# A change to a kernel

A Trainium2 kernel in raw Bass. Each change is traced through the code before it is run; then its result is given, and at the end why.

## The inputs

The reference program's inputs, by name, type and shape:

~~~text
x: float32 [8, 112, 512]
ctx_1024: float32 [8, 375, 256]
L0_attn_wq: float32 [512, 512]
L0_attn_wk: float32 [512, 512]
L0_attn_wv: float32 [512, 512]
L0_attn_wo: float32 [512, 512]
L0_xattn_Wq: float32 [512, 2048]
L0_xattn_Wk: float32 [256, 2048]
L0_xattn_Wv: float32 [256, 2048]
L0_xattn_Wo: float32 [2048, 512]
L0_xattn_gq: float32 [128]
L0_xattn_gk: float32 [128]
L0_ffn_gate_w: float32 [8, 512]
L0_ffn_gate_bias: float32 [8]
L0_ffn_shared_gw: float32 [1408, 512]
L0_ffn_shared_dw: float32 [512, 704]
L0_ffn_up_w: float32 [8, 704, 512]
L0_ffn_down_w: float32 [8, 512, 352]
~~~

## The kernel

This version passes the check below. Parts that the changes do not touch are left out, as marked.

~~~python
from contextlib import ExitStack
import concourse.bass as bass
from concourse import mybir
F32 = mybir.dt.float32
F32R = mybir.dt.float32r
U32 = mybir.dt.uint32
ALU = mybir.AluOpType
ACT = mybir.ActivationFunctionType
AX_X = mybir.AxisListType.X
P = 128
BANK = 512
B, T, D = 8, 112, 512
TOK = B * T
DC = D // P
HALF = B // 2
HT = HALF * T
# ... lines 17 to 19 left out
SA_HEADS, SA_DH, WINDOW = 16, 32, 64
QUAD = P // SA_DH
QUADS = SA_HEADS // QUAD
SA_SCALE = float(SA_DH) ** -0.5
XA_HEADS, XA_DH = 16, 128
KV, CD = 375, 256
CC = CD // P
KT_N = 3
KT = KV // KT_N
KVP = KV + 1
PAIRS = XA_HEADS // 2
PW = 2 * XA_DH
# ... lines 32 to 37 left out
def hold(eng, sem, i, per, n):
    if isinstance(i, int) and i * per + n <= 0:
        return
    eng.wait_ge(sem, i * per + n)
# ... lines 42 to 54 left out
def three_products(pe, out, st_hi, st_lo, mv_hi, mv_lo, first, last):
    pe.matmul(out, st_hi, mv_hi, start=first, stop=False)
    pe.matmul(out, st_lo, mv_hi, start=False, stop=False)
    return pe.matmul(out, st_hi, mv_lo, start=False, stop=last)
def layer_norm_stages(nc, env, sem):
    resid, st, mv, rstd, half = env["resid"], env["ln_stats"], env["ln_mv"], env["ln_rstd"], env["neg_half"]
# ... lines 61 to 76 left out
def turn_stages(nc, env, sem, bank):
    resid, hi, lo, ident = env["resid"], env["xT_hi"], env["xT_lo"], env["ident"]
    view = bank[:, 0:DC * T].rearrange("p (c t) -> p c t", c=DC)
    def turn(pe, b):
# ... lines 81 to 83 left out
        for c in range(DC):
            mm = pe.transpose(bank[:, c * T:(c + 1) * T], resid[0:T, b, c * P:(c + 1) * P], ident[0:T, 0:T])
# ... lines 86 to 96 left out
def self_attention(nc, env, xT, x, ctxT, wvT, w_quads):
    LAG, HEAD = 4, 5
    N = QUADS * B
    resid, xT_hi, xT_lo, ident = env["resid"], env["xT_hi"], env["xT_lo"], env["ident"]
    ctx_hi, ctx_lo = env["ctx_hi"], env["ctx_lo"]
    with ExitStack() as es:
# ... lines 103 to 108 left out
        wv_raw = sb("wv_raw", [P, DC, D])
        wv_hi, wv_lo = sb("wv_hi", [P, DC, D], F32R), sb("wv_lo", [P, DC, D], F32R)
        w_raw = sb("w_raw", [P, 3, D])
        w_hi, w_lo = sb("w_hi", [P, 3, D], F32R), sb("w_lo", [P, 3, D], F32R)
        V = sb("V", [P, B, D])
# ... lines 114 to 116 left out
        probs = sb("probs", [P, 4, QUAD, T])
        probsT = sb("probsT", [P, 2, QUAD * T])
        o_nat = sb("o_nat", [P, 2, P])
        oT_hi, oT_lo = sb("oT_hi", [P, 2, T], F32R), sb("oT_lo", [P, 2, T], F32R)
        row_max, neg_max = sb("row_max", [P, 4, QUAD]), sb("neg_max", [P, 4, QUAD])
        row_sum, inv_sum = sb("row_sum", [P, 4, QUAD]), sb("inv_sum", [P, 4, QUAD])
        scores_ps = ps("scores_ps", [P, QUAD, BANK])
        probsT_ps = ps("probsT_ps", [P, BANK])
        o_ps = ps("o_ps", [P, BANK])
        y_ps = ps("y_ps", [P, BANK])
# ... lines 127 to 131 left out
        sem = {n: es.enter_context(nc.semaphore("sa_" + n)) for n in names}
# ... lines 133 to 139 left out
            hold(pool, sem["y_ready"], i, B, B * q)
# ... lines 141 to 147 left out
        def _(sp):
# ... lines 149 to 155 left out
            sp.dma_start(ctx_raw[:], ctxT[:, :, B // 2 * KV:B * KV]).then_inc(sem["ctx_loaded"], 16)
            with sp.Fori(1, QUADS) as q:
                sp.wait_ge(sem["qk_lo_done"], q)
                sp.dma_start(w_raw[:, 0:2, :], w_quads[q, :, 0:2, :]).then_inc(sem["qk_loaded"], 16)
                sp.wait_ge(sem["wo_lo_done"], q)
                sp.dma_start(w_raw[:, 2, :], w_quads[q, :, 2, :]).then_inc(sem["wo_loaded"], 16)
        @block.gpsimd
        def _(pool):
# ... lines 164 to 174 left out
            pool.tensor_copy(wv_hi[:], wv_raw[:]).then_inc(sem["wv_hi_done"], 1)
            split_qk_hi(pool, 0, 0)
            split_wo_hi(pool, 0, 0)
            for half in range(2):
# ... lines 179 to 182 left out
                pool.tensor_tensor(ctx_lo[:, :, cols], ctx_raw[:], ctx_hi[:, :, cols].bitcast(F32),
                                   ALU.subtract).then_inc(sem["ctx_lo_done"], 1)
# ... lines 185 to 191 left out
        def _(act):
            act.wait_ge(sem["xT_loaded"], 16)
            for c in range(DC):
                act.copy(xT_hi[:, c, :], xT_raw[:, c, :]).then_inc(sem["xT_hi_done"], 1)
            for b in range(B):
                act.wait_ge(sem["v_ready"], b + 1)
                act.copy(V[0:T, b, :], scores_ps[0:T, b % QUAD, :]).then_inc(sem["v_copied"], 1)
            def proj_out(i, p):
# ... lines 200 to 202 left out
                act.copy(dst[:, g * HT:(g + 1) * HT], proj_ps[:, 0:HT]).then_inc(sem["proj_copied"], 1)
            proj_out(0, 0)
            proj_out(0, 1)
            def slot(s, i):
                u = s - 4
                if u >= 0:
                    hold(act, sem["oT_ready"], i, B, u + 1)
                    hold(act, sem["y_ready"], i, B, u - 1)
                    act.copy(oT_hi[:, u % 2, :], o_ps[:, 0:T]).then_inc(sem["oT_hi_done"], 1)
                u = s - 2
                if 0 <= u < N:
                    hold(act, sem["probsT_ready"], i, B, u + 1)
                    hold(act, sem["o_ready"], i, B, u - 1)
                    act.copy(probsT[0:T, u % 2, :], probsT_ps[0:T, 0:QUAD * T]).then_inc(sem["probsT_copied"], 1)
# ... lines 217 to 220 left out
                if u < N:
                    hold(act, sem["negmax_ready"], i, B, u + 1)
                    hold(act, sem["probsT_ready"], i, B, u - 3)
                    for r in range(QUAD):
                        act.activation(probs[0:T, u % 4, r, :], masked[0:T, u % 2, r, :], ACT.Exp,
                                       bias=neg_max[0:T, u % 4, r:r + 1], scale=SA_SCALE,
                                       accum_out=row_sum[0:T, u % 4, r:r + 1]).then_inc(sem["exp_done"], 1)
            run_slots(act, slot, HEAD, LAG, QUADS)
        @block.vector
        def _(dve):
            dve.wait_ge(sem["wv_hi_done"], 1)
            dve.tensor_tensor(wv_lo[:], wv_raw[:], wv_hi[:].bitcast(F32), ALU.subtract).then_inc(sem["wv_lo_done"], 1)
            for c in range(DC):
                dve.wait_ge(sem["xT_hi_done"], c + 1)
                dve.tensor_tensor(xT_lo[:, c, :], xT_raw[:, c, :], xT_hi[:, c, :].bitcast(F32),
                                  ALU.subtract).then_inc(sem["xT_lo_done"], 1)
            def split_qk_lo(i, q):
                hold(dve, sem["qk_hi_done"], i, 1, q + 1)
                dve.tensor_tensor(w_lo[:, 0:2, :], w_raw[:, 0:2, :], w_hi[:, 0:2, :].bitcast(F32),
                                  ALU.subtract).then_inc(sem["qk_lo_done"], 1)
            def split_wo_lo(i, q):
                hold(dve, sem["wo_hi_done"], i, 1, q + 1)
                dve.tensor_tensor(w_lo[:, 2, :], w_raw[:, 2, :], w_hi[:, 2, :].bitcast(F32),
                                  ALU.subtract).then_inc(sem["wo_lo_done"], 1)
# ... lines 245 to 248 left out
            def slot(s, i):
                u = s - 4
                if u >= 0:
                    hold(dve, sem["oT_hi_done"], i, B, u + 1)
                    dve.tensor_tensor(oT_lo[:, u % 2, :], o_ps[:, 0:T], oT_hi[:, u % 2, :].bitcast(F32),
                                      ALU.subtract).then_inc(sem["oT_lo_done"], 1)
# ... lines 255 to 257 left out
                if u < N:
                    hold(dve, sem["scores_ready"], i, B, u + 1)
                    hold(dve, sem["exp_done"], i, QUAD * B, QUAD * (u - 1))
                    dve.tensor_tensor(masked[0:T, u % 2], scores_ps[0:T, :, 0:T], mask[0:T],
                                      ALU.add).then_inc(sem["masked_done"], 1)
                    hold(dve, sem["masked_done"], i, B, u + 1)
                    dve.tensor_reduce(row_max[0:T, u % 4, :], masked[0:T, u % 2], AX_X, ALU.max).then_inc(sem["max_ready"], 1)
                    hold(dve, sem["max_ready"], i, B, u + 1)
                    dve.tensor_scalar(neg_max[0:T, u % 4, :], row_max[0:T, u % 4, :], -SA_SCALE, None,
                                      ALU.mult).then_inc(sem["negmax_ready"], 1)
# ... lines 268 to 270 left out
                if 0 <= u < N:
                    hold(dve, sem["exp_done"], i, QUAD * B, QUAD * (u + 1))
                    dve.reciprocal(inv_sum[0:T, u % 4, :], row_sum[0:T, u % 4, :]).then_inc(sem["inv_ready"], 1)
                u = s - 3
                if 0 <= u < N:
                    hold(dve, sem["o_ready"], i, B, u + 1)
                    hold(dve, sem["inv_ready"], i, B, u + 1)
                    hold(dve, sem["oT_ready"], i, B, u - 1)
                    dve.tensor_tensor(o_nat[0:T, u % 2, :].rearrange("p (h d) -> p h d", h=QUAD),
                                      o_ps[0:T, 0:P].rearrange("p (h d) -> p h d", h=QUAD),
                                      inv_sum[0:T, u % 4, :].unsqueeze(2).broadcast_to([T, QUAD, SA_DH]),
                                      ALU.mult).then_inc(sem["o_scaled"], 1)
                u = s - 4
                if u >= 0:
                    hold(dve, sem["y_ready"], i, B, u + 1)
                    hold(dve, sem["y_added"], i, B, u)
                    dve.tensor_tensor(resid[0:T, u % B, :], resid[0:T, u % B, :], y_ps[0:T, :],
                                      ALU.add).then_inc(sem["y_added"], 1)
            run_slots(dve, slot, HEAD, LAG, QUADS)
        @block.tensor
        def _(pe):
            pe.wait_ge(sem["wv_lo_done"], 1)
            pe.wait_ge(sem["xT_lo_done"], DC)
            for b in range(B):
                if b >= QUAD:
                    pe.wait_ge(sem["v_copied"], b - QUAD + 1)
                cols = slice(b * T, (b + 1) * T)
                for c in range(DC):
                    mm = three_products(pe, scores_ps[0:T, b % QUAD, :], xT_hi[:, c, cols], xT_lo[:, c, cols],
                                        wv_hi[:, c, :], wv_lo[:, c, :], c == 0, c == DC - 1)
                mm.then_inc(sem["v_ready"], 1)
            def project(i, p):
                hold(pe, sem["qk_lo_done"], i, 1, p // 4 + 1)
                hold(pe, sem["proj_copied"], i, 4, p)
                g = p // 2 % 2
                for c in range(DC):
                    w = slice(c * P, (c + 1) * P)
                    mm = three_products(pe, proj_ps[:, 0:HT], w_hi[:, p % 2, w], w_lo[:, p % 2, w],
                                        xT_hi[:, c, g * HT:(g + 1) * HT], xT_lo[:, c, g * HT:(g + 1) * HT],
                                        c == 0, c == DC - 1)
                mm.then_inc(sem["proj_ready"], 1)
            project(0, 0)
            project(0, 1)
            pe.wait_ge(sem["v_copied"], B)
            pe.wait_ge(sem["consts_set"], 7)
            def slot(s, i):
# ... lines 317 to 321 left out
                if u < N:
                    hold(pe, sem["proj_copied"], i, 4, 4 * (u // B) + 2 * (u % B // HALF) + 2)
                    hold(pe, sem["masked_done"], i, B, u)
                    cols = slice(u % B * T, (u % B + 1) * T)
                    for r in range(QUAD):
                        rows = slice(r * SA_DH, (r + 1) * SA_DH)
                        mm = pe.matmul(scores_ps[0:T, r, 0:T], qT[rows, cols], kT[rows, cols], start=True, stop=True)
                    mm.then_inc(sem["scores_ready"], 1)
                u = s - 2
                if 0 <= u < N:
                    hold(pe, sem["exp_done"], i, QUAD * B, QUAD * (u + 1))
                    hold(pe, sem["probsT_copied"], i, B, u)
                    for r in range(QUAD):
                        mm = pe.transpose(probsT_ps[0:T, r * T:(r + 1) * T], probs[0:T, u % 4, r, :], ident[0:T, 0:T])
                    mm.then_inc(sem["probsT_ready"], 1)
                p = proj_in(s)
                if p is not None:
                    project(i, p)
                u = s - 3
                if 0 <= u < N:
                    hold(pe, sem["probsT_copied"], i, B, u + 1)
                    hold(pe, sem["oT_lo_done"], i, B, u)
                    for r in range(QUAD):
                        head = (i + u // B) * P + r * SA_DH
                        mm = pe.matmul(o_ps[0:T, r * SA_DH:(r + 1) * SA_DH], probsT[0:T, u % 2, r * T:(r + 1) * T],
                                       V[0:T, u % B, bass.ds(head, SA_DH)], start=True, stop=True)
                    mm.then_inc(sem["o_ready"], 1)
                u = s - 4
                if u >= 0:
                    hold(pe, sem["wo_lo_done"], i, 1, u // B + 1)
                    hold(pe, sem["oT_lo_done"], i, B, u + 1)
                    hold(pe, sem["y_added"], i, B, u)
                    three_products(pe, y_ps[0:T, :], oT_hi[:, u % 2, :], oT_lo[:, u % 2, :], w_hi[:, 2, :], w_lo[:, 2, :],
                                   True, True).then_inc(sem["y_ready"], 1)
            run_slots(pe, slot, HEAD, LAG, QUADS)
def cross_attention(nc, env, w_pairs, gains):
    LAG, HEAD = 3, 3
    N = PAIRS * B
    resid, xT_hi, xT_lo, ident = env["resid"], env["xT_hi"], env["xT_lo"], env["ident"]
    ctx_hi, ctx_lo = env["ctx_hi"], env["ctx_lo"]
    with ExitStack() as es:
# ... lines 363 to 366 left out
        wq_raw, wk_raw, wv_raw, wo_raw = (sb("wq_raw", [P, DC, PW]), sb("wk_raw", [P, CC, PW]),
                                          sb("wv_raw", [P, CC, PW]), sb("wo_raw", [P, 2, D]))
        wq_hi, wq_lo = sb("wq_hi", [P, DC, PW], F32R), sb("wq_lo", [P, DC, PW], F32R)
        wk_hi, wk_lo = sb("wk_hi", [P, CC, PW], F32R), sb("wk_lo", [P, CC, PW], F32R)
        wv_hi, wv_lo = sb("wv_hi", [P, CC, PW], F32R), sb("wv_lo", [P, CC, PW], F32R)
        wo_hi, wo_lo = sb("wo_hi", [P, 2, D], F32R), sb("wo_lo", [P, 2, D], F32R)
# ... lines 373 to 375 left out
        q_ms, q_scale = sb("q_ms", [P, 2, 2, HALF]), sb("q_scale", [P, 2, 2, HALF])
        k_sq, k_hat = sb("k_sq", [P, KT_N * PW]), sb("k_hat", [P, KT_N * PW])
        k_ss, k_ms, k_inv = sb("k_ss", [P, 2 * KT_N]), sb("k_ms", [P, 2 * KT_N]), sb("k_inv", [P, 2 * KT_N])
        sum_eps = sb("sum_eps", [P, 2 * KT_N])
        kT_hi, kT_lo = sb("kT_hi", [P, 2, KVP], F32R), sb("kT_lo", [P, 2, KVP], F32R)
        V = sb("V", [P, 4, KT_N * PW])
        probs = sb("probs", [P, 2, 2, KV])
        probsT = sb("probsT", [P, 2, 2, KT_N * T])
        oT_hi, oT_lo = sb("oT_hi", [P, 2, 2, T], F32R), sb("oT_lo", [P, 2, 2, T], F32R)
        row_max, bias = sb("row_max", [P, 2, 2]), sb("bias", [P, 2, 2])
        row_sum, inv_sum = sb("row_sum", [P, 2, 2]), sb("inv_sum", [P, 2, 2])
        k01_ps = ps("k01_ps", [P, BANK])
        kv2_ps = ps("kv2_ps", [P, BANK])
        v01_ps = ps("v01_ps", [P, BANK])
        turn_ps = ps("turn_ps", [P, 2, BANK])
        scores_ps = ps("scores_ps", [P, 2, BANK])
        y_ps = ps("y_ps", [P, BANK])
        names = """wq_loaded wk_loaded wv_loaded wo_loaded gains_loaded gain_ready pads_set
            wq_hi_done wq_lo_done wk_hi_done wk_lo_done wv_hi_done wv_lo_done wo_hi_done wo_lo_done
            q_ready q_hi_done q_sq_done q_lo_done qss_ready qms_done q_scale_done
            k_ready k_sq_done kss_done kms_done kinv_done khat_done v_ready v_copied
            kT_ready kT_hi_done kT_lo_done scores_ready max_done bias_ready exp_done inv_done probs_done
            probsT_ready probsT_0_done probsT_1_done o_ready oT_hi_done oT_lo_done y_ready y_added""".split()
        sem = {n: es.enter_context(nc.semaphore("xa_" + n)) for n in names + LN_SEMS + TURN_SEMS}
        ln_stats, ln_power, ln_apply = layer_norm_stages(nc, env, sem)
        turn, turn_high, turn_low = turn_stages(nc, env, sem, y_ps)
        block = es.enter_context(nc.Block())
        def split_hi(pool, i, q, name, raw, hi, done, per, count):
            hold(pool, sem[name + "_loaded"], i, 16, 16 * (q + 1))
            hold(pool, sem[done], i, per, count)
            round_high(pool, hi[:], raw[:], env["zero"]).then_inc(sem[name + "_hi_done"], 1)
        def split_lo(dve, i, q, name, raw, hi, lo):
            hold(dve, sem[name + "_hi_done"], i, 1, q + 1)
            dve.tensor_tensor(lo[:], raw[:], hi[:].bitcast(F32), ALU.subtract).then_inc(sem[name + "_lo_done"], 1)
        def proj_after(s):
            p = {1: 2, 2: 3, 5: 4, 6: 5}.get(s % B)
            if p is None or 4 * (s // B) + p >= 4 * PAIRS:
                return None
            return 4 * (s // B) + p
        def squares_after(s):
            k = {3: 1, 7: 2}.get(s % B)
            if k is None or 2 * (s // B) + k >= 2 * PAIRS:
# ... lines 418 to 420 left out
        def _(sp):
            loads = ((wk_raw, "wk", slice(4 * PW, 6 * PW)), (wv_raw, "wv", slice(6 * PW, 8 * PW)),
                     (wq_raw, "wq", slice(0, 4 * PW)), (wo_raw, "wo", slice(8 * PW, 12 * PW)))
            for raw, name, cols in loads:
                sp.dma_start(raw[:].rearrange("p a n -> p (a n)"), w_pairs[0, :, cols]).then_inc(sem[name + "_loaded"], 16)
                if name == "wq":
                    sp.dma_start(gain_in[:], gains).then_inc(sem["gains_loaded"], 16)
            with sp.Fori(1, PAIRS) as q:
# ... lines 429 to 432 left out
        @block.gpsimd
        def _(pool):
            pool.memset(kT_hi[:, :, KV:KVP].bitcast(F32), 0.0).then_inc(sem["pads_set"], 1)
            pool.memset(kT_lo[:, :, KV:KVP].bitcast(F32), 0.0).then_inc(sem["pads_set"], 1)
            pool.memset(sum_eps[:], XA_DH * RMS_EPS).then_inc(sem["pads_set"], 1)
            split_hi(pool, 0, 0, "wk", wk_raw, wk_hi, "k_ready", B, 0)
            split_hi(pool, 0, 0, "wv", wv_raw, wv_hi, "v_ready", 2 * B, 0)
            split_hi(pool, 0, 0, "wq", wq_raw, wq_hi, "q_ready", 4, 0)
            pool.wait_ge(sem["gains_loaded"], 16)
            pool.tensor_scalar(gain[:], gain_in[:, 0:1], gain_in[:, 1:2], XA_SCALE * XA_DH, ALU.mult,
                               ALU.mult).then_inc(sem["gain_ready"], 1)
            ln_power(pool)
            def query_scale(i, k):
                g = k % 2
                hold(pool, sem["qms_done"], i, 2, k + 1)
                hold(pool, sem["exp_done"], i, 2 * B, B * (k - 1))
                pool.tensor_tensor(q_scale[0:T, g], q_ms[0:T, g], env["neg_half"][0:T, 0:2 * HALF].rearrange(
                    "p (a b) -> p a b", a=2), ALU.pow).then_inc(sem["q_scale_done"], 1)
# ... lines 451 to 458 stand in the diff
                    pool.tensor_tensor(k_ms[0:KT, :], k_ss[0:KT, :], sum_eps[0:KT, :], ALU.add).then_inc(sem["kms_done"], 1)
                    hold(pool, sem["kms_done"], i, B, u + 1)
# ... lines 461 to 478 stand in the diff
                if s == 0:
                    query_scale(0, 0)
            run_slots(pool, slot, HEAD, LAG, PAIRS)
        @block.scalar
        def _(act):
            def queries_out(i, p):
                g, h = p // 2 % 2, p % 2
                hold(act, sem["q_ready"], i, 4, p + 1)
                act.activation(qT_hi[:, h, g * HT:(g + 1) * HT], y_ps[:, 0:HT], ACT.Copy,
                               scale=gain[:, 0:1]).then_inc(sem["q_hi_done"], 1)
                if h == 0:
# ... lines 490 to 499 stand in the diff
                    hold(act, sem["kss_done"], i, B, u)
# ... lines 501 to 506 stand in the diff
                    hold(act, sem["probsT_ready"], i, B, u - 1)
                    for h in range(2):
                        act.activation(probs[0:T, u % 2, h, :], scores_ps[0:T, h, 0:KV], ACT.Exp,
# ... lines 510 to 534 stand in the diff
                if s == 0:
                    for b in range(B):
                        turn_high(act, b)
                    act.wait_ge(sem["gain_ready"], 1)
                    queries_out(0, 0)
                    queries_out(0, 1)
            run_slots(act, slot, HEAD, LAG, PAIRS)
        @block.vector
        def _(dve):
            ln_stats(dve)
            split_lo(dve, 0, 0, "wk", wk_raw, wk_hi, wk_lo)
            split_lo(dve, 0, 0, "wv", wv_raw, wv_hi, wv_lo)
            ln_apply(dve)
            def queries_out(i, p):
                g, h = p // 2 % 2, p % 2
                cols = slice(g * HT, (g + 1) * HT)
                hold(dve, sem["q_sq_done"], i, 4, p + 1)
                dve.scalar_tensor_tensor(out=qT_lo[:, h, cols], in0=y_ps[:, 0:HT], scalar=gain[:, 0:1],
                                         in1=qT_hi[:, h, cols].bitcast(F32), op0=ALU.mult,
                                         op1=ALU.subtract).then_inc(sem["q_lo_done"], 1)
            def mean_squares(i, k):
                hold(dve, sem["qss_ready"], i, 2, k + 1)
                hold(dve, sem["q_scale_done"], i, 2, k - 1)
# ... lines 558 to 572 stand in the diff
                    hold(dve, sem["kms_done"], i, B, u)
                    dve.tensor_reduce(k_ss[0:KT, :], k_sq[0:KT, :].rearrange("p (a d) -> p a d", d=XA_DH), AX_X,
# ... lines 575 to 589 stand in the diff
                    hold(dve, sem["kT_ready"], i, B, u)
                    dve.tensor_tensor(k_hat[0:KT, 0:2 * PW].rearrange("p (a d) -> p a d", d=XA_DH),
                                      k01_ps[0:KT, :].rearrange("p (a d) -> p a d", d=XA_DH),
                                      k_inv[0:KT, 0:4].unsqueeze(2).broadcast_to([KT, 4, XA_DH]),
                                      ALU.mult).then_inc(sem["khat_done"], 1)
                    dve.tensor_tensor(k_hat[0:KT, 2 * PW:3 * PW].rearrange("p (a d) -> p a d", d=XA_DH),
# ... lines 596 to 626 stand in the diff
                k = squares_after(s)
                if k is not None:
                    mean_squares(i, k)
                if s == 0:
                    for b in range(B):
                        turn_low(dve, b)
                    split_lo(dve, 0, 0, "wq", wq_raw, wq_hi, wq_lo)
                    dve.wait_ge(sem["gain_ready"], 1)
                    queries_out(0, 0)
                    queries_out(0, 1)
                    mean_squares(0, 0)
            run_slots(dve, slot, HEAD, LAG, PAIRS)
        @block.tensor
        def _(pe):
            def project(out, u, tile, w_hi, w_lo):
                cols = slice(u % B * KV + tile * KT, u % B * KV + (tile + 1) * KT)
                for c in range(CC):
                    mm = three_products(pe, out, ctx_hi[:, c, cols], ctx_lo[:, c, cols], w_hi[:, c, :], w_lo[:, c, :],
                                        c == 0, c == CC - 1)
                return mm
            def queries(i, p):
                g, h = p // 2 % 2, p % 2
                hold(pe, sem["wq_lo_done"], i, 1, p // 4 + 1)
                hold(pe, sem["q_lo_done"], i, 4, p)
                for c in range(DC):
                    w = slice(h * XA_DH, (h + 1) * XA_DH)
                    mm = three_products(pe, y_ps[:, 0:HT], wq_hi[:, c, w], wq_lo[:, c, w],
                                        xT_hi[:, c, g * HT:(g + 1) * HT], xT_lo[:, c, g * HT:(g + 1) * HT],
                                        c == 0, c == DC - 1)
                mm.then_inc(sem["q_ready"], 1)
            def sum_squares(i, k):
                hold(pe, sem["q_sq_done"], i, 4, 2 * k + 2)
                hold(pe, sem["q_lo_done"], i, 4, 2 * k + 2)
                for h in range(2):
                    for b in range(HALF):
                        at = h * HALF + b
                        mm = pe.matmul(y_ps[0:T, at:at + 1], q_sq[:, h, b * T:(b + 1) * T], env["ones"][:, 0:1],
# ... lines 664 to 669 stand in the diff
                    hold(pe, sem["oT_lo_done"], i, B, u - 1)
                    for h in range(2):
                        for t in range(KT_N):
# ... lines 673 to 686 stand in the diff
                    hold(pe, sem["q_lo_done"], i, 4, 4 * (u // B) + 2 * (u % B // HALF) + 2)
                    hold(pe, sem["exp_done"], i, 2 * B, 2 * u)
                    cols = slice(u % B * T, (u % B + 1) * T)
                    for h in range(2):
                        mm = three_products(pe, scores_ps[0:T, h, 0:KVP], qT_hi[:, h, cols], qT_lo[:, h, cols],
                                            kT_hi[:, h, :], kT_lo[:, h, :], True, True)
                    mm.then_inc(sem["scores_ready"], 1)
                u = s - 2
                if 0 <= u < N:
                    hold(pe, sem["probs_done"], i, B, u + 1)
                    if s - 1 < N:
                        hold(pe, sem["kT_lo_done"], i, B, u + 2)
                    else:
                        hold(pe, sem["oT_lo_done"], i, B, u)
                    for h in range(2):
                        for t in range(KT_N):
                            mm = pe.transpose(turn_ps[0:KT, h, t * T:(t + 1) * T], probs[0:T, u % 2, h, t * KT:(t + 1) * KT],
                                              ident[0:T, 0:T])
# ... lines 705 to 737 stand in the diff
                    queries(i, p)
                if k is not None:
                    hold(pe, sem["y_added"], i, B, s - 2)
                    sum_squares(i, k)
                if s == 0:
                    for b in range(B):
                        turn(pe, b)
                    pe.wait_ge(sem["turn_lo"], B)
                    queries(0, 0)
                    queries(0, 1)
                    sum_squares(0, 0)
            def read_out(s, i):
                hold(pe, sem["y_added"], i, B, s - 3)
                p, k = proj_after(s - 1), squares_after(s - 1)
                if p is not None:
                    hold(pe, sem["q_lo_done"], i, 4, p + 1)
                if k is not None:
                    hold(pe, sem["qms_done"], i, 2, k + 1)
            pe.wait_ge(sem["pads_set"], 3)
            run_slots(pe, slot, HEAD, LAG, PAIRS)
def experts(nc, env, gateT, gate_bias, w_up, w_down, out):
    resid, xT_hi, xT_lo = env["resid"], env["xT_hi"], env["xT_lo"]
    E = EXPERTS
    with ExitStack() as es:
# ... lines 762 to 778 left out
        y_ps = ps("y_ps", [P, 2, BANK])
        turn_ps = ps("turn_ps", [P, BANK])
        logit_ps = ps("logit_ps", [P, BANK])
        names = """gate_loaded up_loaded down_loaded iota_set logits_ready logits_exp router up_hi_done up_lo_done down_hi_done
            down_lo_done up_ready silu_done mul_done h_hi_done h_lo_done y_ready share_set y_added out_ln out_mean out_pow
            out_done stored""".split()
        sem = {n: es.enter_context(nc.semaphore("ex_" + n)) for n in names + LN_SEMS + TURN_SEMS}
# ... lines 786 to 788 left out
        turn, turn_high, turn_low = turn_stages(nc, env, sem, turn_ps)
        block = es.enter_context(nc.Block())
        @block.sync
        def _(sp):
# ... lines 793 to 801 left out
            for b in range(B):
                sp.wait_ge(sem["out_done"], b + 1)
                sp.dma_start(out[b], resid[0:T, b, :]).then_inc(sem["stored"], 16)
            sp.wait_ge(sem["stored"], 16 * B)
        @block.gpsimd
        def _(pool):
# ... lines 808 to 810 left out
            with pool.Fori(0, UNITS_E) as e:
                pool.wait_ge(sem["up_hi_done"], e + 1)
                pool.tensor_tensor(up_lo[:], up_raw[:], up_hi[:].bitcast(F32), ALU.subtract).then_inc(sem["up_lo_done"], 1)
                pool.wait_ge(sem["down_loaded"], e * 32 + 32)
                pool.wait_ge(sem["y_ready"], e * B)
                round_high(pool, down_hi[:, 0:2, :], down_raw[:, 0:2, :], env["zero"]).then_inc(sem["down_hi_done"], 1)
                round_high(pool, down_hi[0:HID - 2 * P, 2, :], down_raw[0:HID - 2 * P, 2, :], env["zero"]).then_inc(sem["down_hi_done"], 1)
                for j in range(UPS):
# ... lines 819 to 824 left out
                    pool.tensor_tensor(h_lo[0:m, c, cols], h_full[0:m, j % 2, :], h_hi[0:m, c, cols].bitcast(F32),
                                       ALU.subtract).then_inc(sem["h_lo_done"], 1)
                pool.wait_ge(sem["y_ready"], e * B + HALF)
            out_power(pool)
        @block.scalar
        def _(act):
# ... lines 831 to 835 left out
            with act.Fori(0, UNITS_E) as e:
                act.wait_ge(sem["up_loaded"], e * 16 + 16)
                act.wait_ge(sem["up_ready"], e * UPS)
                act.copy(up_hi[:], up_raw[:]).then_inc(sem["up_hi_done"], 1)
# ... lines 840 to 848 left out
        def _(dve):
# ... lines 850 to 859 left out
            step(dve.tensor_scalar(score[0:T], score[0:T], 1.0, None, ALU.add))
            step(dve.reciprocal(score[0:T], score[0:T]))
            dve.wait_ge(sem["gate_loaded"], 32)
            step(dve.tensor_tensor(chosen[0:T], score[0:T], gate_b[0:T, :].unsqueeze(1).broadcast_to([T, B, E]), ALU.add))
# ... lines 864 to 868 left out
            for k in range(2):
                step(dve.tensor_tensor(onehot[0:T, k], iota_e[0:T], top_f[0:T, :, k:k + 1].broadcast_to([T, B, E]),
                                       ALU.is_equal))
            step(dve.tensor_tensor(onehot[0:T, 0], onehot[0:T, 0], onehot[0:T, 1], ALU.add))
            step(dve.tensor_tensor(onehot[0:T, 0], onehot[0:T, 0], score[0:T], ALU.mult))
            step(dve.tensor_reduce(total[0:T, 0, :], onehot[0:T, 0], AX_X, ALU.add))
            step(dve.reciprocal(total[0:T, 1, :], total[0:T, 0, :]))
            step(dve.memset(share[0:T, :, E:UNITS_E], 1.0))
            step(dve.tensor_tensor(share[0:T, :, 0:E], onehot[0:T, 0],
                                   total[0:T, 1, :].unsqueeze(2).broadcast_to([T, B, E]), ALU.mult))
            with dve.Fori(0, UNITS_E) as e:
                dve.wait_ge(sem["down_hi_done"], e * 2 + 2)
                dve.tensor_tensor(down_lo[:, 0:2, :], down_raw[:, 0:2, :], down_hi[:, 0:2, :].bitcast(F32), ALU.subtract)
                dve.tensor_tensor(down_lo[0:HID - 2 * P, 2, :], down_raw[0:HID - 2 * P, 2, :],
                                  down_hi[0:HID - 2 * P, 2, :].bitcast(F32), ALU.subtract).then_inc(sem["down_lo_done"], 1)
                dve.wait_ge(sem["y_added"], e * B)
                dve.tensor_copy(share_e[0:T, :], share[0:T, :, bass.ds(e, 1)].rearrange("p b o -> p (b o)")).then_inc(sem["share_set"], 1)
                for j in range(UPS):
# ... lines 887 to 892 left out
                    dve.tensor_tensor(h_full[0:m, j % 2, :], silu_g[0:m, j % 2, :], gu_ps[0:m, j % 2, 1, 0:HT],
                                      ALU.mult).then_inc(sem["mul_done"], 1)
                dve.wait_ge(sem["share_set"], e + 1)
                for b in range(B):
                    dve.wait_ge(sem["y_ready"], e * B + b + 1)
                    dve.wait_ge(sem["y_added"], e * B + b)
                    dve.scalar_tensor_tensor(out=resid[0:T, b, :], in0=y_ps[0:T, b % 2, :], scalar=share_e[0:T, b:b + 1],
                                             in1=resid[0:T, b, :], op0=ALU.mult, op1=ALU.add).then_inc(sem["y_added"], 1)
            dve.wait_ge(sem["y_added"], UNITS_E * B)
# ... lines 902 to 904 left out
        def _(pe):
# ... lines 906 to 909 left out
            for b in range(B):
                cols = slice(b * T, (b + 1) * T)
                for c in range(DC):
                    for part in (xT_hi, xT_lo):
                        mm = pe.matmul(logit_ps[0:T, b * E:(b + 1) * E], part[:, c, cols].bitcast(F32), gate_w[:, c, :],
                                       start=(c == 0 and part is xT_hi), stop=(c == DC - 1 and part is xT_lo))
            mm.then_inc(sem["logits_ready"], 1)
            with pe.Fori(0, UNITS_E) as e:
                pe.wait_ge(sem["up_lo_done"], e + 1)
                for j in range(UPS):
# ... lines 920 to 926 left out
                    for half in range(2):
                        w = slice(half * HID + at, half * HID + at + m)
                        for d in range(DC):
                            mm = three_products(pe, gu_ps[0:m, j % 2, half, 0:HT], up_hi[:, d, w], up_lo[:, d, w],
                                                xT_hi[:, d, cols], xT_lo[:, d, cols], d == 0, d == DC - 1)
                    mm.then_inc(sem["up_ready"], 1)
                pe.wait_ge(sem["down_lo_done"], e + 1)
                for b in range(B):
                    if b == 0:
                        pe.wait_ge(sem["h_lo_done"], e * UPS + HC)
                    if b == HALF:
                        pe.wait_ge(sem["h_lo_done"], e * UPS + UPS)
                    if b < 2:
                        pe.wait_ge(sem["y_added"], e * B)
                    else:
                        pe.wait_ge(sem["y_added"], e * B + b - 1)
                    cols = slice(b * T, (b + 1) * T)
                    for c, (_, m) in enumerate(HID_TILES):
                        mm = three_products(pe, y_ps[0:T, b % 2, :], h_hi[0:m, c, cols], h_lo[0:m, c, cols],
                                            down_hi[0:m, c, :], down_lo[0:m, c, :], c == 0, c == HC - 1)
                    mm.then_inc(sem["y_ready"], 1)
def decoder_layer(nc, xT, x, ctxT, wvT, w_quads, w_pairs, gains, gateT, gate_bias, w_up, w_down, out):
    with ExitStack() as es:
        def sb(name, shape, dt=F32):
            return es.enter_context(nc.sbuf_tensor(name, shape, dt))
        env = {
            "resid": sb("resid", [P, B, D]),
# ... lines 954 to 963 left out
        with ExitStack() as ctx_es:
            for name in ("ctx_hi", "ctx_lo"):
                env[name] = ctx_es.enter_context(nc.sbuf_tensor(name, [P, CC, B * KV], F32R))
# ... lines 967 to 1021 left out
~~~

## The check

Each version is built for the chip and then run in the instruction-level simulator with its race detector on. The run must end, and the outputs must be finite and agree with the reference within bounds. A version can fail by a data race, a semaphore race, a deadlock, NaN or inf, wrong values, a read of memory that it has not written, or a refusal by the build. The simulator fills memory that was never written with NaN and refuses most reads of bytes that still belong to an earlier tile.

## Change 1, to the kernel above

~~~diff
--- before.py
+++ after.py
@@ -451,8 +451,6 @@
             def slot(s, i):
                 if s % B == 0 and 1 <= s // B < PAIRS:
                     split_hi(pool, i, s // B, "wv", wv_raw, wv_hi, "v_ready", 2 * B, 2 * B * (s // B))
-                if s % B == 3:
-                    split_hi(pool, i, s // B, "wo", wo_raw, wo_hi, "y_ready", B, B * (s // B))
                 u = s
                 if u < N:
                     hold(pool, sem["kss_done"], i, B, u + 1)
@@ -461,18 +459,20 @@
                     hold(pool, sem["khat_done"], i, 2 * B, 2 * u)
                     pool.tensor_tensor(k_inv[0:KT, :], k_ms[0:KT, :], env["neg_half"][0:KT, 0:2 * KT_N],
                                        ALU.pow).then_inc(sem["kinv_done"], 1)
-                u = s - 1
-                if 0 <= u < N:
-                    hold(pool, sem["inv_done"], i, B, u + 1)
-                    pool.tensor_tensor(probs[0:T, u % 2], probs[0:T, u % 2],
-                                       inv_sum[0:T, u % 2, :].unsqueeze(2).broadcast_to([T, 2, KV]),
-                                       ALU.mult).then_inc(sem["probs_done"], 1)
                 if s % B == 3 and s // B + 1 < PAIRS:
                     q = s // B + 1
                     split_hi(pool, i, q, "wq", wq_raw, wq_hi, "q_ready", 4, 4 * q)
                 if s % B == 7 and s // B + 1 < PAIRS:
                     q = s // B + 1
                     split_hi(pool, i, q, "wk", wk_raw, wk_hi, "k_ready", 2 * B, 2 * B * q)
+                u = s - 1
+                if 0 <= u < N:
+                    hold(pool, sem["inv_done"], i, B, u + 1)
+                    pool.tensor_tensor(probs[0:T, u % 2], probs[0:T, u % 2],
+                                       inv_sum[0:T, u % 2, :].unsqueeze(2).broadcast_to([T, 2, KV]),
+                                       ALU.mult).then_inc(sem["probs_done"], 1)
+                if s % B == 2 and s // B < PAIRS:
+                    split_hi(pool, i, s // B, "wo", wo_raw, wo_hi, "y_ready", B, B * (s // B))
                 k = squares_after(s)
                 if k is not None:
                     query_scale(i, k)
@@ -490,10 +490,6 @@
                     hold(act, sem["qss_ready"], i, 2, p // 2)
                 act.activation(q_sq[:, h, :], y_ps[:, 0:HT], ACT.Square).then_inc(sem["q_sq_done"], 1)
             def slot(s, i):
-                u = s - 1
-                if 0 <= u < N:
-                    hold(act, sem["kT_ready"], i, B, u + 1)
-                    act.copy(kT_hi[:, :, 0:KV], turn_ps[:, :, 0:KV]).then_inc(sem["kT_hi_done"], 1)
                 u = s
                 if u < N:
                     hold(act, sem["k_ready"], i, 2 * B, 2 * u + 1)
@@ -501,6 +497,20 @@
                     act.activation(k_sq[0:KT, 0:2 * PW], k01_ps[0:KT, :], ACT.Square).then_inc(sem["k_sq_done"], 1)
                     hold(act, sem["k_ready"], i, 2 * B, 2 * u + 2)
                     act.activation(k_sq[0:KT, 2 * PW:3 * PW], kv2_ps[0:KT, 0:PW], ACT.Square).then_inc(sem["k_sq_done"], 1)
+                u = s - 1
+                if 0 <= u < N:
+                    hold(act, sem["kT_ready"], i, B, u + 1)
+                    act.copy(kT_hi[:, :, 0:KV], turn_ps[:, :, 0:KV]).then_inc(sem["kT_hi_done"], 1)
+                u = s
+                if u < N:
+                    hold(act, sem["v_ready"], i, 2 * B, 2 * u + 1)
+                    hold(act, sem["o_ready"], i, B, u - 3)
+                    act.copy(V[0:KT, u % 4, 0:2 * PW], v01_ps[0:KT, :]).then_inc(sem["v_copied"], 1)
+                u = s - 2
+                if 0 <= u < N:
+                    hold(act, sem["probsT_ready"], i, B, u + 1)
+                    hold(act, sem["o_ready"], i, B, u - 1)
+                    act.copy(probsT[0:KT, u % 2, 0, :], turn_ps[0:KT, 0, 0:KT_N * T]).then_inc(sem["probsT_0_done"], 1)
                 u = s - 1
                 if 0 <= u < N:
                     hold(act, sem["bias_ready"], i, B, u + 1)
@@ -510,25 +520,15 @@
                                        bias=bias[0:T, u % 2, h:h + 1],
                                        scale=q_scale[0:T, u % B // HALF, h, u % HALF:u % HALF + 1],
                                        accum_out=row_sum[0:T, u % 2, h:h + 1]).then_inc(sem["exp_done"], 1)
-                u = s - 2
-                if 0 <= u < N:
-                    hold(act, sem["probsT_ready"], i, B, u + 1)
-                    hold(act, sem["o_ready"], i, B, u - 1)
-                    act.copy(probsT[0:KT, u % 2, 0, :], turn_ps[0:KT, 0, 0:KT_N * T]).then_inc(sem["probsT_0_done"], 1)
-                u = s
-                if u < N:
-                    hold(act, sem["v_ready"], i, 2 * B, 2 * u + 1)
-                    hold(act, sem["o_ready"], i, B, u - 3)
-                    act.copy(V[0:KT, u % 4, 0:2 * PW], v01_ps[0:KT, :]).then_inc(sem["v_copied"], 1)
+                u = s
+                if u < N:
+                    hold(act, sem["v_ready"], i, 2 * B, 2 * u + 2)
+                    act.copy(V[0:KT, u % 4, 2 * PW:3 * PW], kv2_ps[0:KT, PW:2 * PW]).then_inc(sem["v_copied"], 1)
                 u = s - 2
                 if 0 <= u < N:
                     hold(act, sem["o_ready"], i, B, u + 1)
                     hold(act, sem["y_ready"], i, B, u - 1)
                     act.copy(oT_hi[:, u % 2], turn_ps[:, :, 0:T]).then_inc(sem["oT_hi_done"], 1)
-                u = s
-                if u < N:
-                    hold(act, sem["v_ready"], i, 2 * B, 2 * u + 2)
-                    act.copy(V[0:KT, u % 4, 2 * PW:3 * PW], kv2_ps[0:KT, PW:2 * PW]).then_inc(sem["v_copied"], 1)
                 p = proj_after(s)
                 if p is not None:
                     queries_out(i, p)
@@ -558,15 +558,6 @@
                 dve.tensor_scalar(q_ms[0:T, k % 2].rearrange("p a b -> p (a b)"), y_ps[0:T, 0:2 * HALF], XA_DH * RMS_EPS,
                                   None, ALU.add).then_inc(sem["qms_done"], 1)
             def slot(s, i):
-                if s % B == 0 and 1 <= s // B < PAIRS:
-                    split_lo(dve, i, s // B, "wv", wv_raw, wv_hi, wv_lo)
-                if s % B == 3:
-                    split_lo(dve, i, s // B, "wo", wo_raw, wo_hi, wo_lo)
-                u = s - 1
-                if 0 <= u < N:
-                    hold(dve, sem["kT_hi_done"], i, B, u + 1)
-                    dve.tensor_tensor(kT_lo[:, :, 0:KV], turn_ps[:, :, 0:KV], kT_hi[:, :, 0:KV].bitcast(F32),
-                                      ALU.subtract).then_inc(sem["kT_lo_done"], 1)
                 u = s
                 if u < N:
                     hold(dve, sem["k_sq_done"], i, 2 * B, 2 * u + 2)
@@ -575,15 +566,17 @@
                                       ALU.add).then_inc(sem["kss_done"], 1)
                 u = s - 1
                 if 0 <= u < N:
-                    hold(dve, sem["scores_ready"], i, B, u + 1)
-                    hold(dve, sem["bias_ready"], i, B, u)
-                    dve.tensor_reduce(row_max[0:T, u % 2, :], scores_ps[0:T, :, 0:KV], AX_X, ALU.max).then_inc(sem["max_done"], 1)
-                    hold(dve, sem["max_done"], i, B, u + 1)
-                    hold(dve, sem["q_scale_done"], i, 2, 2 * (u // B) + u % B // HALF + 1)
-                    hold(dve, sem["exp_done"], i, 2 * B, 2 * (u - 1))
-                    dve.scalar_tensor_tensor(out=bias[0:T, u % 2, :], in0=row_max[0:T, u % 2, :], scalar=-1.0,
-                                             in1=q_scale[0:T, u % B // HALF, :, u % HALF], op0=ALU.mult,
-                                             op1=ALU.mult).then_inc(sem["bias_ready"], 1)
+                    hold(dve, sem["kT_hi_done"], i, B, u + 1)
+                    dve.tensor_tensor(kT_lo[:, :, 0:KV], turn_ps[:, :, 0:KV], kT_hi[:, :, 0:KV].bitcast(F32),
+                                      ALU.subtract).then_inc(sem["kT_lo_done"], 1)
+                if s % B == 0 and 1 <= s // B < PAIRS:
+                    split_lo(dve, i, s // B, "wv", wv_raw, wv_hi, wv_lo)
+                u = s - 3
+                if 0 <= u < N:
+                    hold(dve, sem["y_ready"], i, B, u + 1)
+                    hold(dve, sem["y_added"], i, B, u)
+                    dve.tensor_tensor(resid[0:T, u % B, :], resid[0:T, u % B, :], y_ps[0:T, :],
+                                      ALU.add).then_inc(sem["y_added"], 1)
                 u = s
                 if u < N:
                     hold(dve, sem["kinv_done"], i, B, u + 1)
@@ -596,31 +589,38 @@
                                       kv2_ps[0:KT, 0:PW].rearrange("p (a d) -> p a d", d=XA_DH),
                                       k_inv[0:KT, 4:6].unsqueeze(2).broadcast_to([KT, 2, XA_DH]),
                                       ALU.mult).then_inc(sem["khat_done"], 1)
+                u = s - 1
+                if 0 <= u < N:
+                    hold(dve, sem["scores_ready"], i, B, u + 1)
+                    hold(dve, sem["bias_ready"], i, B, u)
+                    dve.tensor_reduce(row_max[0:T, u % 2, :], scores_ps[0:T, :, 0:KV], AX_X, ALU.max).then_inc(sem["max_done"], 1)
+                    hold(dve, sem["max_done"], i, B, u + 1)
+                    hold(dve, sem["q_scale_done"], i, 2, 2 * (u // B) + u % B // HALF + 1)
+                    hold(dve, sem["exp_done"], i, 2 * B, 2 * (u - 1))
+                    dve.scalar_tensor_tensor(out=bias[0:T, u % 2, :], in0=row_max[0:T, u % 2, :], scalar=-1.0,
+                                             in1=q_scale[0:T, u % B // HALF, :, u % HALF], op0=ALU.mult,
+                                             op1=ALU.mult).then_inc(sem["bias_ready"], 1)
                 u = s - 2
                 if 0 <= u < N:
                     hold(dve, sem["probsT_ready"], i, B, u + 1)
                     hold(dve, sem["o_ready"], i, B, u - 1)
                     dve.tensor_copy(probsT[0:KT, u % 2, 1, :], turn_ps[0:KT, 1, 0:KT_N * T]).then_inc(sem["probsT_1_done"], 1)
+                if s % B == 3 and s // B + 1 < PAIRS:
+                    split_lo(dve, i, s // B + 1, "wq", wq_raw, wq_hi, wq_lo)
+                if s % B == 7 and s // B + 1 < PAIRS:
+                    split_lo(dve, i, s // B + 1, "wk", wk_raw, wk_hi, wk_lo)
                 u = s - 1
                 if 0 <= u < N:
                     hold(dve, sem["exp_done"], i, 2 * B, 2 * (u + 1))
                     hold(dve, sem["probs_done"], i, B, u - 1)
                     dve.reciprocal(inv_sum[0:T, u % 2, :], row_sum[0:T, u % 2, :]).then_inc(sem["inv_done"], 1)
-                if s % B == 3 and s // B + 1 < PAIRS:
-                    split_lo(dve, i, s // B + 1, "wq", wq_raw, wq_hi, wq_lo)
                 u = s - 2
                 if 0 <= u < N:
                     hold(dve, sem["oT_hi_done"], i, B, u + 1)
                     dve.tensor_tensor(oT_lo[:, u % 2], turn_ps[:, :, 0:T], oT_hi[:, u % 2].bitcast(F32),
                                       ALU.subtract).then_inc(sem["oT_lo_done"], 1)
-                u = s - 3
-                if 0 <= u < N:
-                    hold(dve, sem["y_ready"], i, B, u + 1)
-                    hold(dve, sem["y_added"], i, B, u)
-                    dve.tensor_tensor(resid[0:T, u % B, :], resid[0:T, u % B, :], y_ps[0:T, :],
-                                      ALU.add).then_inc(sem["y_added"], 1)
-                if s % B == 7 and s // B + 1 < PAIRS:
-                    split_lo(dve, i, s // B + 1, "wk", wk_raw, wk_hi, wk_lo)
+                if s % B == 2 and s // B < PAIRS:
+                    split_lo(dve, i, s // B, "wo", wo_raw, wo_hi, wo_lo)
                 p = proj_after(s)
                 if p is not None:
                     queries_out(i, p)
@@ -664,6 +664,14 @@
                                        start=True, stop=True)
                 mm.then_inc(sem["qss_ready"], 1)
             def slot(s, i):
+                u = s
+                if u < N:
+                    hold(pe, sem["wk_lo_done"], i, 1, u // B + 1)
+                    hold(pe, sem["khat_done"], i, 2 * B, 2 * u)
+                    project(k01_ps[0:KT, 0:PW], u, 0, wk_hi, wk_lo)
+                    project(k01_ps[0:KT, PW:2 * PW], u, 1, wk_hi, wk_lo).then_inc(sem["k_ready"], 1)
+                    hold(pe, sem["v_copied"], i, 2 * B, 2 * u)
+                    project(kv2_ps[0:KT, 0:PW], u, 2, wk_hi, wk_lo).then_inc(sem["k_ready"], 1)
                 u = s - 1
                 if 0 <= u < N:
                     hold(pe, sem["khat_done"], i, 2 * B, 2 * u + 2)
@@ -673,14 +681,20 @@
                             at = (2 * t + h) * XA_DH
                             mm = pe.transpose(turn_ps[:, h, t * KT:(t + 1) * KT], k_hat[0:KT, at:at + XA_DH], ident[0:KT, 0:KT])
                     mm.then_inc(sem["kT_ready"], 1)
-                u = s
-                if u < N:
-                    hold(pe, sem["wk_lo_done"], i, 1, u // B + 1)
-                    hold(pe, sem["khat_done"], i, 2 * B, 2 * u)
-                    project(k01_ps[0:KT, 0:PW], u, 0, wk_hi, wk_lo)
-                    project(k01_ps[0:KT, PW:2 * PW], u, 1, wk_hi, wk_lo).then_inc(sem["k_ready"], 1)
-                    hold(pe, sem["v_copied"], i, 2 * B, 2 * u)
-                    project(kv2_ps[0:KT, 0:PW], u, 2, wk_hi, wk_lo).then_inc(sem["k_ready"], 1)
+                u = s - 3
+                if 0 <= u < N:
+                    hold(pe, sem["wo_lo_done"], i, 1, u // B + 1)
+                    hold(pe, sem["oT_lo_done"], i, B, u + 1)
+                    read_out(s, i)
+                    for h in range(2):
+                        mm = three_products(pe, y_ps[0:T, :], oT_hi[:, u % 2, h, :], oT_lo[:, u % 2, h, :], wo_hi[:, h, :],
+                                            wo_lo[:, h, :], h == 0, h == 1)
+                    mm.then_inc(sem["y_ready"], 1)
+                u = s
+                if u < N:
+                    hold(pe, sem["wv_lo_done"], i, 1, u // B + 1)
+                    project(v01_ps[0:KT, 0:PW], u, 0, wv_hi, wv_lo)
+                    project(v01_ps[0:KT, PW:2 * PW], u, 1, wv_hi, wv_lo).then_inc(sem["v_ready"], 1)
                 u = s - 1
                 if 0 <= u < N:
                     hold(pe, sem["kT_lo_done"], i, B, u + 1)
@@ -705,33 +719,18 @@
                     mm.then_inc(sem["probsT_ready"], 1)
                 u = s
                 if u < N:
-                    hold(pe, sem["wv_lo_done"], i, 1, u // B + 1)
-                    project(v01_ps[0:KT, 0:PW], u, 0, wv_hi, wv_lo)
-                    project(v01_ps[0:KT, PW:2 * PW], u, 1, wv_hi, wv_lo).then_inc(sem["v_ready"], 1)
+                    hold(pe, sem["khat_done"], i, 2 * B, 2 * u + 2)
+                    project(kv2_ps[0:KT, PW:2 * PW], u, 2, wv_hi, wv_lo).then_inc(sem["v_ready"], 1)
                 u = s - 2
                 if 0 <= u < N:
-                    hold(pe, sem["probsT_0_done"], i, B, u + 1)
-                    hold(pe, sem["probsT_1_done"], i, B, u + 1)
                     hold(pe, sem["v_copied"], i, 2 * B, 2 * u + 2)
                     for h in range(2):
+                        hold(pe, sem[f"probsT_{h}_done"], i, B, u + 1)
                         for t in range(KT_N):
                             at = (2 * t + h) * XA_DH
                             mm = pe.matmul(turn_ps[:, h, 0:T], V[0:KT, u % 4, at:at + XA_DH],
                                            probsT[0:KT, u % 2, h, t * T:(t + 1) * T], start=(t == 0), stop=(t == KT_N - 1))
                     mm.then_inc(sem["o_ready"], 1)
-                u = s - 3
-                if 0 <= u < N:
-                    hold(pe, sem["wo_lo_done"], i, 1, u // B + 1)
-                    hold(pe, sem["oT_lo_done"], i, B, u + 1)
-                    read_out(s, i)
-                    for h in range(2):
-                        mm = three_products(pe, y_ps[0:T, :], oT_hi[:, u % 2, h, :], oT_lo[:, u % 2, h, :], wo_hi[:, h, :],
-                                            wo_lo[:, h, :], h == 0, h == 1)
-                    mm.then_inc(sem["y_ready"], 1)
-                u = s
-                if u < N:
-                    hold(pe, sem["khat_done"], i, 2 * B, 2 * u + 2)
-                    project(kv2_ps[0:KT, PW:2 * PW], u, 2, wv_hi, wv_lo).then_inc(sem["v_ready"], 1)
                 p, k = proj_after(s), squares_after(s)
                 if p is not None:
                     hold(pe, sem["y_added"], i, B, s - 2)
~~~

### Trace

1. Hunks, in order.
- Pool: `wo` split moves from `s % B == 3` to the end of `s % B == 2`, guarded `s // B < PAIRS`; the `probs` multiply moves behind the wq/wk splits.
- ACT: k_sq, kT_hi, V first part, probsT half 0, exp, V second part, oT_hi. Touches k01_ps, turn_ps, v01_ps, kv2_ps, scores_ps.
- DVE: kss, kT_lo, wv lo, resid add, khat, max/bias, probsT half 1, wq/wk lo, reciprocal, oT_lo, wo lo.
- PE: k, kT, y, v01, scores, probsT, kv2's V part, o. The o waits become `probsT_{h}_done` per h.

2. Trip counts of the moved wo split. The run_slots body is left out. With HEAD 3, LAG 3 and static `u < N` tests, the fitting reading is head 0..2, body 3..10 for i = 0..6, tail 59..66. Head s=2 gives q=0. Body s=10 gives q=1+i, so 1..7. Tail s=66 has 66//8 = 8 and is excluded, as on DVE. That makes eight splits on both engines. Body waits are wo_loaded 16i+32 and y_ready 8i+8, both matching.

3. Can wo wait on something behind it? At s=10 Pool needs y_ready 8, y(7), which is PE slot 10, u=s-3, its third group. That group needs oT_lo_done 8 (DVE slot 9), wo_lo_done 1 and y_added 7 (slot 9). None needs Pool past this point. y(8) in slot 11 waits wo_lo_done 2, produced at the end of DVE slot 10. The overwrite of wo_hi/wo_lo follows y(7), so old readers are finished.

4. Other splits. wq at s=3 waits q_ready 4, reached in slot 2. wk at s=7 waits k_ready 16, PE's first group of slot 7. Pool issues both before `probs`; DVE takes both lows before the reciprocal that feeds `inv_done`, so there is no cycle. wv low at s=8 sits behind kss and kT_lo, which need only PE's k and kT groups, ahead of v01. The SP waits are partly left out; even if all four lo_done waits came first, wo_lo ends in slot 8q+2 and the next wq is wanted in 8q+3.

5. Middle trip s=20, searching for a cycle. PE k(20) needs khat 40 and v_copied 40, from slot 19. kT(19) needs khat 40 and oT_lo 18. y(17) needs oT_lo 18. v01(20) follows. ACT squares then kT_hi; DVE kss then kT_lo(19). Scores(19) needs kT_lo 20 and exp_done 38 (slot 19). probsT(18) needs probs_done 19, Pool slot 19, and kT_lo 20. kv2 V needs khat 42: DVE passed resid on y_ready 18 and khat on kinv plus kT_ready 20, all already issued. ACT V1, probsT_0, then exp(19) on bias 20; DVE bias needs scores 20. o(18) needs v_copied 38 and probsT 19. Every edge points backwards; it closes.

6. turn_ps, two banks. kT(19) overwrites o(17) after oT_lo 18. probsT(18) overwrites kT(19) after kT_lo 20. Does o for h=0 hit DVE's read of half 1? It writes `turn_ps[:, 0, 0:T]`, bank 0, after `probsT_0_done`; DVE reads `turn_ps[0:KT, 1, ...]`, bank 1. The Trainium skill's PSUM page makes different banks free of collision. h=1 writes after `probsT_1_done`. oT_hi waits o_ready, which follows both halves.

7. kv2_ps and v01_ps. k(20) writes kv2 after v_copied 40, covering both V copies of 19, and v01(20) comes later on PE. The V part of kv2 waits `2 * u + 2` of khat, so squares and khat reads are over. V[u%4] waits o_ready u-3, meaning o(u-4) is done; the second copy follows it on ACT. v_ready stays 2u+1 then 2u+2.

8. y_ps with y now early. Slot s reads behind read_out: y_added s-3, and q_lo_done or qms_done of slot s-1. Queries then wait y_added s-2, DVE's resid of slot s. In slot 1 that count is -1 and skipped; does queries(2) overwrite y_ps under mean_squares(0,0)? Scores(0) in slot 1 waits kT_lo_done 1, and DVE issues kT_lo after mean_squares. DVE is strict FIFO and PE matmuls run in program order, so the read is covered.

9. Double buffers. exp writes probs[u%2] after probsT_ready u-1. kT_hi is rewritten after kT_ready u+1, which follows scores(u-1) in PE program order. oT_hi waits y_ready u-1; probsT waits o_ready u-1. bias waits exp_done 2(u-1). qT group 0 is rewritten in slot 5, after scores(3) in slot 4.

10. Tail. s=64: probsT(62) waits kT_lo_done 64, kT(63), available. s=65: probsT(63) takes the else branch, oT_lo_done 63, from slot 64. s=66: y(63) only.

11. Weighing: no operand or shape changes, counts agree, and no cycle appears. The riskiest new access is o's h=0 write beside DVE's half-1 read, closed by `hold(pe, sem[f"probsT_{h}_done"], i, B, u + 1)` and the bank index h. Residual doubt is the unseen run_slots and SP lines. The forecast is a pass.

Verdict before the run: it passes the check (chance of passing: 88 in 100).

### Result

The version passed the check.

## Why change 1 passed

A near version deadlocked:

~~~text
DeadlockException: Deadlock detected!
simulate(): machine quiescent with 20 timeline(s) still parked — deadlock:
  Core 0: DVE waits for PL, PL waits for DVE.
  The program has branches, so an instruction said to be still to come may never run.
  Core 0: DVE is stuck at I-2547 (TensorTensor, kernel.py:409): xa_wq_hi
~~~

From that version to this one:

~~~diff
--- before.py
+++ after.py
@@ -460,10 +460,4 @@
                     pool.tensor_tensor(k_inv[0:KT, :], k_ms[0:KT, :], env["neg_half"][0:KT, 0:2 * KT_N],
                                        ALU.pow).then_inc(sem["kinv_done"], 1)
-                u = s - 1
-                if 0 <= u < N:
-                    hold(pool, sem["inv_done"], i, B, u + 1)
-                    pool.tensor_tensor(probs[0:T, u % 2], probs[0:T, u % 2],
-                                       inv_sum[0:T, u % 2, :].unsqueeze(2).broadcast_to([T, 2, KV]),
-                                       ALU.mult).then_inc(sem["probs_done"], 1)
                 if s % B == 3 and s // B + 1 < PAIRS:
                     q = s // B + 1
@@ -472,4 +466,10 @@
                     q = s // B + 1
                     split_hi(pool, i, q, "wk", wk_raw, wk_hi, "k_ready", 2 * B, 2 * B * q)
+                u = s - 1
+                if 0 <= u < N:
+                    hold(pool, sem["inv_done"], i, B, u + 1)
+                    pool.tensor_tensor(probs[0:T, u % 2], probs[0:T, u % 2],
+                                       inv_sum[0:T, u % 2, :].unsqueeze(2).broadcast_to([T, 2, KV]),
+                                       ALU.mult).then_inc(sem["probs_done"], 1)
                 if s % B == 2 and s // B < PAIRS:
                     split_hi(pool, i, s // B, "wo", wo_raw, wo_hi, "y_ready", B, B * (s // B))
~~~

The easiest place to break is the order of the weight splits against the softmax scaling. In slot 3, DVE runs `split_lo(dve, i, s // B + 1, "wq", wq_raw, wq_hi, wq_lo)` before the reciprocal that increments `inv_done`. It therefore waits for `wq_hi_done` to reach 2, which only Pool's `split_hi` gives. Pool's multiply of `probs` (u = 2) waits for `inv_done` 3. This version issues the wq and wk `split_hi` ahead of that multiply, so DVE gets its high part, runs the reciprocal and releases Pool.

The near version put the multiply first. Pool then waited for `inv_done` 3, behind DVE's wq low split, while DVE waited for `wq_hi_done` 2, behind Pool's multiply. The message says this: "DVE waits for PL, PL waits for DVE", with DVE stuck at I-2547, a TensorTensor on `xa_wq_hi`. The trip is not printed; slot 3 is likely, being the first. Slot 7 has the same shape for wk. The rule comes from the code: each queue issues in program order, so two queues must not each wait on something the other places later.

The trace in hindsight. The forecast was right. Step 4 decided it: "Pool issues both before `probs`; DVE takes both lows before the reciprocal that feeds `inv_done`", exactly the cycle that the near version closes. One phrase there is false: wv low's predecessors "need only PE's k and kT groups". kss also waits for ACT's `k_sq_done` and for Pool's `kms_done` of the slot before, and kT_lo for ACT's `kT_hi_done`; ACT issues both early and Pool's is already issued, so the conclusion stands. Step 3's list for y(7) is also short of one wait: `read_out` at s=10 holds on `q_lo_done` 7 as well, since `proj_after(9)` is 6; DVE gives it in slot 9, so that conclusion stands too. The other counts recomputed agree. Step 2's slot ranges rested on the left-out `run_slots`, and step 4's load order on left-out SP lines; the pass settles that neither stalls this version in the simulator. Chip behaviour was not run.

To carry over. When per-slot blocks are reordered on two in-order queues, pair each wait with its producer's place on the other queue; here a high split must precede any Pool wait on DVE work that sits behind the matching low split.
